# A change to a kernel

A Trainium2 kernel in raw Bass. Each change is traced through the code before it is run; then its result is given, and at the end why.

## The inputs

From the reference program:

~~~python
kernel_name = 'mk_xattn_ffn_d1_seqx_r2_58cb96'
~~~

The reference program's inputs, by name, type and shape:

~~~text
x: float32 [2, 2048, 512]
ctx_768: float32 [2, 77, 384]
L0_xattn_Wq: float32 [512, 512]
L0_xattn_bq: float32 [512]
L0_xattn_Wk: float32 [384, 512]
L0_xattn_bk: float32 [512]
L0_xattn_Wv: float32 [384, 512]
L0_xattn_bv: float32 [512]
L0_xattn_Wo: float32 [512, 512]
L0_xattn_bo: float32 [512]
L0_ffn_U1: float32 [512, 128]
L0_ffn_V1: float32 [128, 2048]
L0_ffn_b1: float32 [2048]
L0_ffn_U2: float32 [2048, 128]
L0_ffn_V2: float32 [128, 512]
L0_ffn_b2: float32 [512]
~~~

## The kernel

This version passes the check below. Parts that the changes do not touch are left out, as marked.

~~~python
import concourse.bass as bass
from concourse import mybir
from contextlib import ExitStack
F32 = mybir.dt.float32
F32R = mybir.dt.float32r
ALU = mybir.AluOpType
ACT = mybir.ActivationFunctionType
AX = mybir.AxisListType
P = 128
B, S, D = 2, 2048, 512
KV, CKV = 77, 384
H = 16
DH = D // H
GH = P // DH
G = H // GH
GW = GH * KV
HKV = H * KV
NCH = -(-HKV // P)
KD = D // P
KC = CKV // P
R, FF = 128, 2048
NFF = FF // P
EPS = 1e-5
CLAMP = 10000.0
SCALE = DH ** -0.5
PIECES = [(h, c) for h in range(H) for c in range(NCH) if c * P < (h + 1) * KV and (c + 1) * P > h * KV]
NP = len(PIECES)
TA = 256
NA = B * S // TA
TPB = S // P
TB = 512
UB = TB // P
NB = B * S // TB
def num(j, b, d=0):
    return 2 * j + (b + d)
def there(total, j, b, d):
    return not isinstance(j, int) or 0 <= 2 * j + b + d < total
def shift(j, b, d):
    return j + (b + d) // 2, (b + d) % 2
def is_block(n, j, b):
    return isinstance(j, int) and 2 * j + b == n
def until(eng, sem, value):
    if not isinstance(value, int) or value > 0:
        eng.wait_ge(sem, value)
def pairs(eng, total, body):
    head, tail = (2, 2) if total > 8 else (1, 1)
    for j in range(head):
        body(j)
    with eng.Fori(head, total // 2 - tail) as j:
        body(j)
    for j in range(total // 2 - tail, total // 2 + 1):
        body(j)
def xattn_ffn(nc, x, ctx, wq, bq, wk, bk, wv, bv, wo, bo, u1, v1, b1, u2, v2, b2, out):
    x_t = x.rearrange("b (t p) d -> (b t) p d", p=P)
    y_dram = nc.dram_tensor("y_between", [B * S, D], F32).ap()
# ... lines 56 to 59 left out
    with stack:
        def sb(name, shape, dt=F32):
            return stack.enter_context(nc.sbuf_tensor(name, shape, dt))
        def sem(name):
            return stack.enter_context(nc.semaphore(name))
# ... lines 65 to 75 left out
        hs = sb("hs_r", [P, 4, 2, TB], F32R)
# ... lines 77 to 81 left out
        q2t = qt_t[:, 4 * TB:6 * TB].rearrange("p (h t) -> p h t", h=2)
# ... lines 83 to 87 left out
        hg = ss[:, 0:4 * TB].rearrange("p (s t) -> p s t", s=4)
# ... lines 89 to 125 left out
        bank = [stack.enter_context(nc.psum_tensor(f"bank{i}", [P, 512], F32)) for i in range(4, 8)]
        ps_s = stack.enter_context(nc.psum_tensor("ps_s", [P, 4, 512], F32))
        B4, B5, B6, B7 = bank
# ... lines 129 to 135 left out
        in_wk, in_wv, in_wo, in_ctx = (sem(n) for n in ("in_wk", "in_wv", "in_wo", "in_ctx"))
        in_wq = [sem(f"in_wq{i}") for i in range(2)]
        in_bias, in_bv, in_bo, in_b2, bias_turned = (sem(n) for n in ("in_bias", "in_bv", "in_bo", "in_b2", "bias_turned"))
        in_ffn, v_placed = sem("in_ffn"), sem("v_placed")
        const_ready, zeroed = sem("const_ready"), sem("zeroed")
        ctx_turned, ctx_copied, k_full, v_full, k_copied, v_copied = (
            sem(n) for n in ("ctx_turned", "ctx_copied", "k_full", "v_full", "k_copied", "v_copied"))
        wq_hi, wq_lo, wq_lo_pool, wo_hi, wo_lo, kb_hi, kb_lo, pad_zero, bias_ready = (
            sem(n) for n in ("wq_hi", "wq_lo", "wq_lo_pool", "wo_hi", "wo_lo", "kb_hi", "kb_lo",
                             "pad_zero", "bias_ready"))
        stats_done, mv_done, var_done, rstd_done, z_done = (
            sem(n) for n in ("stats_done", "mv_done", "var_done", "rstd_done", "z_done"))
        zt_full, zt_hi, zt_lo, q_full, q_hi, q_lo = (
            sem(n) for n in ("zt_full", "zt_hi", "zt_lo", "q_full", "q_hi", "q_lo"))
        s_full, s_clip, s_max, s_sub, s_exp, s_sum, s_rec, s_norm = (
            sem(n) for n in ("s_full", "s_clip", "s_max", "s_sub", "s_exp", "s_sum", "s_rec", "s_norm"))
        pt_full, pt_copied, pv_full, ot_hi, ot_lo, o_full, xb_done, y_done = (
            sem(n) for n in ("pt_full", "pt_copied", "pv_full", "ot_hi", "ot_lo", "o_full",
                             "xb_done", "y_done"))
        ffn_hi = [sem(f"ffn_hi_{n}") for n in ("u1", "v1", "v2", "u2")]
        ffn_lo = [sem(f"ffn_lo_{n}") for n in ("u1", "v1", "v2", "u2")]
        in_y = [sem(f"in_y{i}") for i in range(2)]
        outs = [sem(f"outs{i}") for i in range(2)]
        stats2, mv2, var2, rstd2, z2_done, yb_done = (
            sem(n) for n in ("stats2", "mv2", "var2", "rstd2", "z2_done", "yb_done"))
        z2t_full, z2t_hi, z2t_lo, p1_full, p1_hi, p1_lo = (
            sem(n) for n in ("z2t_full", "z2t_hi", "z2t_lo", "p1_full", "p1_hi", "p1_lo"))
        h_full, h_gelu, h_hi, h_hi_act, h_lo, h_lo_pool, u2_done, q2_hi, q2_lo, o2_full, o2_done = (
            sem(n) for n in ("h_full", "h_gelu", "h_hi", "h_hi_act", "h_lo", "h_lo_pool", "u2_done", "q2_hi", "q2_lo",
                             "o2_full", "o2_done"))
        PASSES = ((0, 0), (0, 1), (1, 0))
        def tile_row(j, b, u):
            return 2 * j + (b * TPB + u)
        def piece_rows(h, c):
            first, end = max(h * KV, c * P), min((h + 1) * KV, (c + 1) * P)
            return first - c * P, first - h * KV, end - first
        block = stack.enter_context(nc.Block())
        def k_heads(b, part):
            for i in range(GH):
                p0 = i * DH
                yield (kblk[p0:p0 + DH, b, part, :, i * KV:(i + 1) * KV], kt_f[p0:p0 + DH, :, b, :])
        wq_half = lambda w, half: w[:, :, half * D // 2:(half + 1) * D // 2]
        TURNS, DOWNS = (4, 6, 8, 10), (5, 7, 9, 11)
        EARLY = 4
        def early(j, b, c):
            return is_block(0, j, b) and c < EARLY
        @block.sync
        def _(sp):
            def held(value):
                return value if isinstance(value, int) else sp.snap(value)
            def load_x(j, b):
                jj, bb = j, b
                for u in range(2):
                    k = 2 * bb + u
                    row = held(tile_row(jj, bb, u))
                    until(sp, z_done, 2 * (2 * jj + bb - 2) + u + 1)
                    sp.dma_start(xa[:, k, :], x_t[row, :, :]).then_inc(in_x[k], 16)
# ... lines 193 to 204 left out
            sp.wait_ge(zeroed, 2)
            for q, (h, c) in enumerate(PIECES):
                p0, kv0, n = piece_rows(h, c)
                sp.dma_start(vrows[p0:p0 + n, :, q, :],
# ... lines 209 to 211 left out
            def load_ffn():
                sp.wait_ge(k_full, 1)
                sp.dma_start(v1_f, v1).then_inc(in_ffn, 16)
                sp.dma_start(u2_f, u2.rearrange("(k p) n -> p k n", p=P)).then_inc(in_ffn, 16)
                sp.dma_start(u1_f, u1.rearrange("(k p) n -> p k n", p=P)).then_inc(in_ffn, 16)
                sp.dma_start(v2_f, v2).then_inc(in_ffn, 16)
            def load_y(j, b):
                at, used = held(j + b * (S // TB)), held(UB * (2 * j + b - 1))
                until(sp, z2_done, used)
                until(sp, yb_done, used)
                sp.dma_start(ya[b], y_b[at, :, :, :]).then_inc(in_y[b], 16)
            def body(j):
                for b in range(2):
                    if is_block(0, j, b):
                        sp.wait_ge(wo_lo, 1)
                    if is_block(3, j, b):
                        load_ffn()
                    if there(NA, j, b, 3) and not (is_block(0, j, b) or is_block(1, j, b)):
                        load_x(*shift(j, b, 3))
                    if is_block(NA - 2, j, b):
                        for k in range(2):
                            sp.wait_ge(y_out[k], 16 * (TB // TA))
                        sp.wait_ge(z_done, 2 * NA)
                        load_y(0, 0)
                    if is_block(NA, j, b):
                        for k in range(2, 4):
                            sp.wait_ge(y_out[k], 16 * (TB // TA))
                        sp.wait_ge(ffn_lo[1], 1)
                        load_y(0, 1)
                    if there(NA, j, b, -2):
                        for u in range(2):
                            k = 2 * b + u
                            row = held(tile_row(j - 1, b, u))
                            sp.wait_ge(y_done, 2 * num(j, b, -2) + u + 1)
                            sp.dma_start(y_t[row, :, :], xb[:, k, :]).then_inc(y_out[k], 16)
                    if there(NA, j, b, 0):
                        for u in range(2):
                            k = 2 * b + u
                            row = held(tile_row(j, b, u))
                            until(sp, y_out[k], 16 * j)
                            sp.dma_start(xb[:, k, :], x_t[row, :, :]).then_inc(in_xb[k], 16)
# ... lines 253 to 255 left out
            def body2(j):
                for b in range(2):
                    if there(NB, j, b, 2):
                        load_y(j + 1, b)
                    if there(NB, j, b, -1):
                        jj, bb = shift(j, b, -1)
                        for t in range(UB):
                            row = held(UB * jj + (bb * TPB + t))
                            sp.wait_ge(o2_done, UB * num(j, b, -1) + t + 1)
                            sp.dma_start(out_t[row, :, :], yb[bb][:, t, :])\
                              .then_inc(outs[bb], 16)
            pairs(sp, NB, body2)
            for b in range(2):
                sp.wait_ge(outs[b], 16 * UB * (NB // 2))
        @block.gpsimd
        def _(pool):
# ... lines 272 to 277 left out
            def rstd_of(j, b):
                n = 2 * j + b
                pool.wait_ge(mv_done, 2 * n + 2)
                until(pool, z_done, 2 * n - 2)
                pool.tensor_tensor(var_e[:, 2 * b:2 * b + 2], mv[:, 2 * b:2 * b + 2, 1], eps_c[:, 0:2],
                                   ALU.add).then_inc(var_done, 1)
                pool.wait_ge(var_done, n + 1)
                pool.tensor_tensor(rstd[:, 2 * b:2 * b + 2], var_e[:, 2 * b:2 * b + 2], mhalf[:, 0:2],
                                   ALU.pow).then_inc(rstd_done, 1)
# ... lines 287 to 290 left out
            pool.tensor_tensor(wq_half(wq_r[:, 1, :, :], 1), wq_half(wq_f, 1),
                               wq_half(wq_r[:, 0, :, :], 1).bitcast(F32), ALU.subtract).then_inc(wq_lo_pool, 1)
            rstd_of(0, 1)
            rstd_of(1, 0)
            pool.wait_ge(wo_hi, 1)
            pool.tensor_tensor(wo_r[:, 1, :, :], wo_f, wo_r[:, 0, :, :].bitcast(F32),
                               ALU.subtract).then_inc(wo_lo, 1)
            def heads(t, k):
                return t[:, k, 0:HKV].rearrange("p (h w) -> p h w", h=H)
            def subtract_max(j, b, u):
                k = 2 * b + u
                pool.wait_ge(s_max, 2 * num(j, b) + u + 1)
                pool.tensor_tensor(heads(sc, k), heads(sc, k),
                                   smax[:, k, :].unsqueeze(2).broadcast_to([P, H, KV]),
                                   ALU.subtract).then_inc(s_sub, 1)
            def normalise(j, b, u):
                k = 2 * b + u
                pool.wait_ge(s_rec, 2 * num(j, b) + u + 1)
                pool.tensor_tensor(heads(sc, k), heads(sc, k),
                                   rsum[:, k, :].unsqueeze(2).broadcast_to([P, H, KV]),
                                   ALU.mult).then_inc(s_norm, 1)
            def x_plus_bo(j, b, u):
                k = 2 * b + u
                if is_block(0, j, b) and u == 0:
                    pool.wait_ge(in_bo, 16)
                pool.wait_ge(in_xb[k], 16 * (j + 1))
                pool.tensor_tensor(xb[:, k, :], xb[:, k, :], bias_row[:, :], ALU.add).then_inc(xb_done, 1)
            def rstd2_of(j, b):
                n = 2 * j + b
                pool.wait_ge(mv2, UB * (n + 1))
                until(pool, z2_done, UB * n)
                pool.tensor_tensor(var_b[:, :, 0], mv_b[:, :, 1], eps_c[:, :], ALU.add).then_inc(var2, 1)
                pool.wait_ge(var2, n + 1)
                pool.tensor_tensor(rstd_b[:, :, 0], var_b[:, :, 0], mhalf[:, :], ALU.pow).then_inc(rstd2, 1)
            def body(j):
                for b in range(2):
                    if is_block(NA - 1, j, b):
                        rstd2_of(0, 0)
                    if there(NA, j, b, -1):
                        normalise(*shift(j, b, -1), 1)
                    if is_block(1, j, b):
                        rstd_of(1, 1)
                    if there(NA, j, b, 0):
                        subtract_max(j, b, 0)
                    if there(NA, j, b, -1):
                        x_plus_bo(*shift(j, b, -1), 0)
                        x_plus_bo(*shift(j, b, -1), 1)
                    if is_block(0, j, b):
                        normalise(0, 0, 0)
                    if there(NA, j, b, 0):
                        subtract_max(j, b, 1)
                        if not is_block(0, j, b):
                            normalise(j, b, 0)
                    if there(NA, j, b, 3) and not is_block(0, j, b):
                        rstd_of(*shift(j, b, 3))
            pairs(pool, NA, body)
            def y_plus_b2(j, b, t):
                if is_block(0, j, b) and t == 0:
                    pool.wait_ge(in_b2, 16)
                    pool.wait_ge(ffn_lo[3], 1)
                if is_block(1, j, b) and t == 0:
                    for k in range(4):
                        pool.wait_ge(y_out[k], 16 * (NA // 2))
                if t == 0:
                    pool.wait_ge(in_y[b], 16 * (j + 1))
                    until(pool, outs[b], 16 * UB * j)
                pool.tensor_tensor(yb[b][:, t, :], ya[b][:, t, :], bias_row[:, :], ALU.add).then_inc(yb_done, 1)
            for t in range(UB):
                y_plus_b2(0, 0, t)
            rstd2_of(0, 1)
            def body2(j):
                for b in range(2):
                    for c in range(NFF):
                        if c % 2 and there(NB, j, b, 0):
                            pool.wait_ge(h_hi_act, 8 * num(j, b) + c // 2 + 1)
                            pool.tensor_tensor(hs[:, c % 4, 1, :], hg[:, c % 4, :],
                                               hs[:, c % 4, 0, :].bitcast(F32), ALU.subtract)\
                                .then_inc(h_lo_pool, 1)
                        if c == 11 and there(NB, j, b, 2):
                            rstd2_of(j + 1, b)
                        if c in (12, 13, 14, 15) and there(NB, j, b, 1):
                            y_plus_b2(*shift(j, b, 1), c - 12)
            pairs(pool, NB, body2)
        @block.scalar
        def _(act):
            for row, v in ((0, bq), (G, bk), (2 * G, b1)):
                n = v.shape[0] // P
                act.dma_start(bias_f[row:row + n, :], v.rearrange("(g p) -> g p", p=P)).then_inc(in_bias, 16)
            act.dma_start(bias_row[:, :], bv.partition_broadcast(P)).then_inc(in_bv, 16)
            def turned_z(j, b):
                n = 2 * j + b
                for u in range(2):
                    bk_ = z_bank(j, b, u)
                    act.wait_ge(zt_full, 2 * n + u + 1)
                    act.activation(zt[:, 0, :, u * P:(u + 1) * P],
                                   bk_[:, :].rearrange("p (k t) -> p k t", k=KD), ACT.Copy).then_inc(zt_hi, 1)
            def q_high(j, b, half):
                n = 2 * j + b
                act.wait_ge(q_full, 2 * n + half + 1)
                for i in range(2):
                    g = 2 * half + i
                    hi = act.activation(qt[:, b, 0, g, :], B4[:, i * TA:(i + 1) * TA], ACT.Identity,
                                        bias=bq_c[:, g:g + 1])
                hi.then_inc(q_hi, 1)
            def k_high(b):
                for dst, src in k_heads(b, 0):
                    last = act.activation(dst, src, ACT.Copy)
                last.then_inc(kb_hi, 1)
            for half in range(2):
                act.wait_ge(in_wq[half], 16)
                act.activation(wq_half(wq_r[:, 0, :, :], half), wq_half(wq_f, half), ACT.Copy).then_inc(wq_hi, 1)
                if half == 0:
                    turned_z(0, 0)
# ... lines 404 to 409 left out
            act.wait_ge(in_wo, 16)
            act.activation(wo_r[:, 0, :, :], wo_f, ACT.Copy).then_inc(wo_hi, 1)
            q_high(0, 0, 1)
            turned_z(0, 1)
            def copy_probs(j, b, u, parts):
                s = 2 * (2 * j + b) + u
                for part in parts:
                    c0, bk_ = 4 * part, (B5, B6, B5)[part]
                    nch = min(4, NCH - c0)
                    act.wait_ge(pt_full, 3 * s + (part + 1))
                    act.activation(pt[:, c0:c0 + nch, u * P:(u + 1) * P],
                                   bk_[:, 0:nch * P].rearrange("p (c t) -> p c t", c=nch),
                                   ACT.Copy).then_inc(pt_copied, 1)
            def exponent(j, b, u):
                k = 2 * b + u
                act.wait_ge(s_sub, 2 * num(j, b) + u + 1)
                act.activation(sc[:, k, 0:HKV], sc[:, k, 0:HKV], ACT.Exp).then_inc(s_exp, 1)
            def heads_high(j, b):
                n = 2 * j + b
                for half, bk_ in ((0, B5), (1, B6)):
                    act.wait_ge(pv_full, 2 * n + half + 1)
                    act.activation(ot[:, 0, 2 * half:2 * half + 2, :],
                                   bk_[:, :].rearrange("p (g t) -> p g t", g=2), ACT.Copy).then_inc(ot_hi, 1)
            def ffn_high(i):
                hi, src = ((u1_r[:, 0, :, :], u1_f), (v1_r[:, 0, :], v1_f), (v2_r[:, 0, :], v2_f),
                           (u2_r[:, 0, :, :], u2_f))[i]
                act.activation(hi, src, ACT.Copy).then_inc(ffn_hi[i], 1)
            def turned_z2(j, b, t):
                act.wait_ge(z2t_full, UB * (2 * j + b) + t + 1)
                act.activation(z2t[:, 0, :, t * P:(t + 1) * P],
                               z2_bank(j, b, t).rearrange("p (k t) -> p k t", k=KD),
                               ACT.Copy).then_inc(z2t_hi, 1)
            def p1_high(j, b):
                act.wait_ge(p1_full, 2 * j + b + 1)
                act.activation(p1t[:, b, 0, :], p1_bank(j, b)[:, :], ACT.Copy).then_inc(p1_hi, 1)
            def body(j):
                for b in range(2):
                    before, after = there(NA, j, b, -1), there(NA, j, b, 1)
                    for u in range(2):
                        if before:
                            copy_probs(*shift(j, b, -1), u, (0, 1))
                        if is_block(NA, j, b) and u == 0:
                            p1_high(0, 0)
                        if after:
                            q_high(*shift(j, b, 1), u)
                        if before:
                            copy_probs(*shift(j, b, -1), u, (2,))
                        if u == 0 and is_block(0, j, b):
                            act.wait_ge(v_copied, 2)
                            act.dma_start(bias_row[:, :], bo.partition_broadcast(P)).then_inc(in_bo, 16)
                        if u == 0 and there(NA, j, b, 0):
                            exponent(j, b, 0)
                    if there(NA, j, b, 2):
                        turned_z(j + 1, b)
                    if is_block(NA - 2, j, b):
                        act.wait_ge(q_full, 2 * NA)
                        act.wait_ge(in_ffn, 4 * 16)
                        ffn_high(0)
                        ffn_high(2)
                        ffn_high(3)
                    if is_block(NA - 1, j, b):
                        turned_z2(0, 0, 0)
                        turned_z2(0, 0, 1)
                    if there(NA, j, b, 0):
                        exponent(j, b, 1)
                    if is_block(NA, j, b):
                        gelu(0, 0, 0)
                        gelu(0, 0, 1)
                        act.wait_ge(xb_done, 2 * NA)
                        act.dma_start(bias_row[:, :], b2.partition_broadcast(P)).then_inc(in_b2, 16)
                    if before:
                        heads_high(*shift(j, b, -1))
                    if is_block(NA, j, b):
                        gelu(0, 0, 2)
                        gelu(0, 0, 3)
                    if is_block(NA - 1, j, b):
                        turned_z2(0, 0, 2)
                        turned_z2(0, 0, 3)
                        act.wait_ge(s_full, 2 * NA)
                        ffn_high(1)
            def gelu(j, b, c):
                n = NFF * num(j, b) + c
                act.wait_ge(h_full, n + 1)
                if not isinstance(j, int) or n >= 4:
                    if c % 2:
                        act.wait_ge(h_lo_pool, 8 * num(j, b) + (c + 1) // 2 - 2)
                    else:
                        act.wait_ge(h_lo, 8 * num(j, b) + c // 2 - 1)
                act.activation(hg[:, c % 4, :], ps_s[:, c % 4, :], ACT.Gelu_apprx_tanh,
                               bias=b1_c[:, c:c + 1]).then_inc(h_gelu, 1)
            pairs(act, NA, body)
            def q2_high(j, b):
                act.wait_ge(u2_done, NFF * (2 * j + b + 1))
                act.activation(q2t[:, 0, :], (B4, B5)[b][:, :], ACT.Copy).then_inc(q2_hi, 1)
            def body2(j):
                for b in range(2):
                    for c in range(NFF):
                        if there(NB, j, b, 0):
                            n = NFF * num(j, b) + c
                            if not early(j, b, c):
                                gelu(j, b, c)
                            if c % 2:
                                if not isinstance(j, int) or n >= 4:
                                    act.wait_ge(u2_done, n - 3)
                                act.wait_ge(h_gelu, n + 1)
                                act.activation(hs[:, c % 4, 0, :], hg[:, c % 4, :], ACT.Copy)\
                                   .then_inc(h_hi_act, 1)
                        if c == 3 and there(NB, j, b, -1):
                            q2_high(*shift(j, b, -1))
                        if c in TURNS and there(NB, j, b, 1):
                            turned_z2(*shift(j, b, 1), TURNS.index(c))
                        if c == 13 and there(NB, j, b, 1):
                            p1_high(*shift(j, b, 1))
            pairs(act, NB, body2)
        @block.vector
        def _(dve):
            def norm_stats(j, b, u):
                k = 2 * b + u
                n = 2 * (2 * j + b) + u
                dve.wait_ge(in_x[k], 16 * (j + 1))
                until(dve, z_done, n - 3)
                dve.bn_stats(stats[:, k, :], xa[:, k, :]).then_inc(stats_done, 1)
                dve.wait_ge(stats_done, n + 1)
                dve.memset(stall[:, :], 0.0)
                dve.bn_aggr(mv[:, k, :], stats[:, k, :]).then_inc(mv_done, 1)
            def norm_z(j, b):
                n = 2 * j + b
                dve.wait_ge(rstd_done, n + 1)
                for u in range(2):
                    k = 2 * b + u
                    until(dve, zt_full, 2 * n + u - 1)
                    dve.tensor_scalar(z[:, u, :], xa[:, k, :], mv[:, k, 0:1], rstd[:, k:k + 1],
                                      ALU.subtract, ALU.mult).then_inc(z_done, 1)
            def turned_z(j, b):
                n = 2 * j + b
                for u in range(2):
                    bk_ = z_bank(j, b, u)
                    dve.wait_ge(zt_hi, 2 * n + u + 1)
                    dve.tensor_tensor(zt[:, 1, :, u * P:(u + 1) * P],
                                      bk_[:, :].rearrange("p (k t) -> p k t", k=KD),
                                      zt[:, 0, :, u * P:(u + 1) * P].bitcast(F32),
                                      ALU.subtract).then_inc(zt_lo, 1)
            def q_low(j, b, half):
                n = 2 * j + b
                dve.wait_ge(q_hi, 2 * n + half + 1)
                for i in range(2):
                    g = 2 * half + i
                    lo = dve.scalar_tensor_tensor(qt[:, b, 1, g, :], B4[:, i * TA:(i + 1) * TA],
                                                  bq_c[:, g:g + 1], qt[:, b, 0, g, :].bitcast(F32),
                                                  ALU.add, ALU.subtract)
                lo.then_inc(q_lo, 1)
            def k_low(b):
                dve.wait_ge(kb_hi, b + 1)
                for (dst, src), (hi, _) in zip(k_heads(b, 1), k_heads(b, 0)):
                    last = dve.tensor_tensor(dst, src, hi.bitcast(F32), ALU.subtract)
                last.then_inc(kb_lo, 1)
            def v_sum(b):
                dve.wait_ge(v_full, b + 1)
                dve.tensor_tensor(v_f[:, b, :], (B5, B7)[b][0:KV, :], bias_row[0:KV, :],
                                  ALU.add).then_inc(v_copied, 1)
            dve.wait_ge(ctx_turned, 1)
            dve.tensor_copy(once[:, 0:KC * B * KV], B7[:, 0:KC * B * KV]).then_inc(ctx_copied, 1)
            dve.wait_ge(bias_turned, 1)
            dve.tensor_copy(bias_c[:, :], B5[:, 0:2 * G + NFF]).then_inc(bias_ready, 1)
            norm_stats(0, 0, 0)
            norm_stats(0, 0, 1)
            norm_z(0, 0)
            dve.wait_ge(wq_hi, 1)
            dve.tensor_tensor(wq_half(wq_r[:, 1, :, :], 0), wq_half(wq_f, 0),
                              wq_half(wq_r[:, 0, :, :], 0).bitcast(F32), ALU.subtract).then_inc(wq_lo, 1)
            turned_z(0, 0)
            dve.wait_ge(k_full, 1)
# ... lines 582 to 599 left out
            def clip(j, b, u):
                k, s = 2 * b + u, 2 * (2 * j + b) + u
                dve.wait_ge(s_full, s + 1)
                until(dve, pt_full, 3 * (s - 3))
                dve.tensor_scalar(sc[:, k, 0:HKV].rearrange("p (g w) -> p g w", g=G), ps_s[:, :, 0:GW],
                                  CLAMP, -CLAMP, ALU.min, ALU.max).then_inc(s_clip, 1)
            def heads(k):
                return sc[:, k, 0:HKV].rearrange("p (h w) -> p h w", h=H)
            def maxima(j, b, u):
                k, s = 2 * b + u, 2 * (2 * j + b) + u
                dve.wait_ge(s_clip, s + 1)
                dve.tensor_reduce(smax[:, k, :], heads(k), AX.X, ALU.max).then_inc(s_max, 1)
            def sums(j, b, u):
                k, s = 2 * b + u, 2 * (2 * j + b) + u
                dve.wait_ge(s_exp, s + 1)
                dve.tensor_reduce(ssum[:, k, :], heads(k), AX.X, ALU.add).then_inc(s_sum, 1)
                dve.wait_ge(s_sum, s + 1)
                dve.reciprocal(rsum[:, k, :], ssum[:, k, :]).then_inc(s_rec, 1)
            def heads_low(j, b):
                n = 2 * j + b
                for half, bk_ in ((0, B5), (1, B6)):
                    dve.wait_ge(ot_hi, 2 * n + half + 1)
                    dve.tensor_tensor(ot[:, 1, 2 * half:2 * half + 2, :],
                                      bk_[:, :].rearrange("p (g t) -> p g t", g=2),
                                      ot[:, 0, 2 * half:2 * half + 2, :].bitcast(F32),
                                      ALU.subtract).then_inc(ot_lo, 1)
            def y_sum(j, b, u):
                k, s = 2 * b + u, 2 * (2 * j + b) + u
                dve.wait_ge(o_full, s + 1)
                dve.wait_ge(xb_done, s + 1)
                dve.tensor_tensor(xb[:, k, :], B7[:, :], xb[:, k, :], ALU.add).then_inc(y_done, 1)
            def ffn_low(i):
                dve.wait_ge(ffn_hi[i], 1)
                lo, src, hi = ((u1_r[:, 1, :, :], u1_f, u1_r[:, 0, :, :]), (v1_r[:, 1, :], v1_f, v1_r[:, 0, :]),
                               (v2_r[:, 1, :], v2_f, v2_r[:, 0, :]), (u2_r[:, 1, :, :], u2_f, u2_r[:, 0, :, :]))[i]
                dve.tensor_tensor(lo, src, hi.bitcast(F32), ALU.subtract).then_inc(ffn_lo[i], 1)
            def norm_stats2(j, b, t):
                n = UB * (2 * j + b) + t
                dve.wait_ge(in_y[b], 16 * (j + 1))
                dve.bn_stats(stats_b[:, t, :], ya[b][:, t, :]).then_inc(stats2, 1)
                dve.wait_ge(stats2, n + 1)
                dve.memset(stall[:, :], 0.0)
                dve.bn_aggr(mv_b[:, t, :], stats_b[:, t, :]).then_inc(mv2, 1)
            def norm_z2(j, b, t):
                n = 2 * j + b
                dve.wait_ge(rstd2, n + 1)
                until(dve, z2t_full, UB * (n - 1) + t + 1)
                dve.tensor_scalar(z2[:, t, :], ya[b][:, t, :], mv_b[:, t, 0:1], rstd_b[:, t, :],
                                  ALU.subtract, ALU.mult).then_inc(z2_done, 1)
            def turned_z2(j, b, t):
                dve.wait_ge(z2t_hi, UB * (2 * j + b) + t + 1)
                dve.tensor_tensor(z2t[:, 1, :, t * P:(t + 1) * P],
                                  z2_bank(j, b, t).rearrange("p (k t) -> p k t", k=KD),
                                  z2t[:, 0, :, t * P:(t + 1) * P].bitcast(F32),
                                  ALU.subtract).then_inc(z2t_lo, 1)
            def p1_low(j, b):
                dve.wait_ge(p1_hi, 2 * j + b + 1)
                dve.tensor_tensor(p1t[:, b, 1, :], p1_bank(j, b)[:, :], p1t[:, b, 0, :].bitcast(F32),
                                  ALU.subtract).then_inc(p1_lo, 1)
            def h_split(j, b, c):
                n = NFF * num(j, b) + c
                dve.wait_ge(h_gelu, n + 1)
                if not isinstance(j, int) or n >= 4:
                    dve.wait_ge(u2_done, n - 3)
                dve.tensor_copy(hs[:, c % 4, 0, :], hg[:, c % 4, :]).then_inc(h_hi, 1)
                dve.wait_ge(h_hi, 8 * num(j, b) + c // 2 + 1)
                dve.tensor_tensor(hs[:, c % 4, 1, :], hg[:, c % 4, :],
                                  hs[:, c % 4, 0, :].bitcast(F32), ALU.subtract).then_inc(h_lo, 1)
            def first_blocks():
                clip(0, 0, 0)
# ... lines 670 to 695 left out
                sums(0, 1, 1)
                heads_low(0, 0)
            def body(j):
                if isinstance(j, int) and j == 0:
                    first_blocks()
                    return
                for b in range(2):
                    here, before, after = there(NA, j, b, 0), there(NA, j, b, -1), there(NA, j, b, 1)
                    for u in range(2):
                        if here:
                            clip(j, b, u)
                            maxima(j, b, u)
                        if u == 1 and here:
                            sums(j, b, 0)
                        if after:
                            q_low(*shift(j, b, 1), u)
                        if u == 0 and there(NA, j, b, 2):
                            norm_z(j + 1, b)
                        if is_block(NA, j, b) and u == 0:
                            p1_low(0, 0)
                            ffn_low(2)
                            ffn_low(3)
                        if there(NA, j, b, -2):
                            y_sum(j - 1, b, u)
                        if is_block(NA + 1, j, b) and u == 0:
                            h_split(0, 0, 2)
                        if is_block(NA - 2, j, b):
                            norm_stats2(0, 0, u)
                        if there(NA, j, b, 3):
                            norm_stats(*shift(j, b, 3), u)
                        if u == 0 and is_block(NA - 1, j, b):
                            for t in range(UB):
                                norm_z2(0, 0, t)
                    if there(NA, j, b, 2):
                        turned_z(j + 1, b)
                    if is_block(NA - 1, j, b):
                        turned_z2(0, 0, 0)
                        turned_z2(0, 0, 1)
                    if here:
                        sums(j, b, 1)
                    if is_block(NA, j, b):
                        for t in range(UB):
                            norm_stats2(0, 1, t)
                    if before:
                        heads_low(*shift(j, b, -1))
                    if is_block(NA - 2, j, b):
                        norm_stats2(0, 0, 2)
                        norm_stats2(0, 0, 3)
                        ffn_low(0)
                    if is_block(NA - 1, j, b):
                        turned_z2(0, 0, 2)
                        turned_z2(0, 0, 3)
                        ffn_low(1)
                    if is_block(NA, j, b):
                        h_split(0, 0, 0)
            pairs(dve, NA, body)
            def q2_low(j, b):
                dve.wait_ge(q2_hi, 2 * j + b + 1)
                dve.tensor_tensor(q2t[:, 1, :], (B4, B5)[b][:, :], q2t[:, 0, :].bitcast(F32),
                                  ALU.subtract).then_inc(q2_lo, 1)
            def out_sum(j, b, t):
                n = UB * (2 * j + b) + t
                dve.wait_ge(o2_full, n + 1)
                dve.wait_ge(yb_done, n + 1)
                dve.tensor_tensor(yb[b][:, t, :], o2_bank(j, b, t), yb[b][:, t, :],
                                  ALU.add).then_inc(o2_done, 1)
            for t in range(UB):
                norm_z2(0, 1, t)
            def body2(j):
                for b in range(2):
                    for c in range(NFF):
                        if there(NB, j, b, 0):
                            if c % 2 == 0 and not early(j, b, c):
                                h_split(j, b, c)
                        if c == 3 and there(NB, j, b, -1):
                            q2_low(*shift(j, b, -1))
                        if c in TURNS and there(NB, j, b, 1):
                            turned_z2(*shift(j, b, 1), TURNS.index(c))
                        if c in DOWNS and there(NB, j, b, -1):
                            out_sum(*shift(j, b, -1), DOWNS.index(c))
                        if c in (7, 8, 9, 10) and there(NB, j, b, 2):
                            norm_stats2(j + 1, b, c - 7)
                        if c in (12, 13, 14, 15) and there(NB, j, b, 2):
                            norm_z2(j + 1, b, c - 12)
                        if c == 13 and there(NB, j, b, 1):
                            p1_low(*shift(j, b, 1))
            pairs(dve, NB, body2)
        @block.tensor
        def _(pe):
            def product(ps, lhs, rhs, first=True, last=True):
                for i, (a, c) in enumerate(PASSES):
                    mm = pe.matmul(ps, lhs(a), rhs(c), start=first and i == 0,
                                   stop=last and i == len(PASSES) - 1)
                return mm
            def turn_z(j, b):
                n = 2 * j + b
# ... lines 792 to 823 left out
            def scores(j, b, u):
                n = 2 * j + b
                pe.wait_ge(q_lo, 2 * n + 2)
                until(pe, s_clip, 2 * n + u)
                for g in range(G):
                    last = product(ps_s[:, g, 0:GW], lambda a: qt[:, b, a, g, u * P:(u + 1) * P],
                                   lambda a: kblk[:, b, a, g, :])
                last.then_inc(s_full, 1)
            def turn_probs(j, b, u, parts):
                k, n = 2 * b + u, 2 * j + b
# ... lines 834 to 855 left out
            def value_steps(g):
                mine = [[(q, c) for q, (hh, c) in enumerate(PIECES) if hh == h]
                        for h in range(g * GH, (g + 1) * GH)]
                for k in range(max(len(m) for m in mine)):
                    for head, m in enumerate(mine):
                        if k < len(m):
                            yield head, *m[k], k == 0, k == len(m) - 1
            def weigh_values(j, b):
                n = 2 * j + b
                pe.wait_ge(pt_copied, 6 * n + 6)
                for half, bk_ in ((0, B5), (1, B6)):
                    if half and (not isinstance(j, int) or n + 3 < NA):
                        pe.wait_ge(zt_lo, 2 * (n + 3) + 1)
                    for i in range(2):
                        for head, q, c, first, final in value_steps(2 * half + i):
                            d0 = head * DH
                            last = pe.matmul(bk_[d0:d0 + DH, i * TA:(i + 1) * TA], vrows[:, b, q, :],
                                             pt[:, c, :], start=first, stop=final)
                    last.then_inc(pv_full, 1)
            def project_out(j, b, u):
                n = 2 * j + b
                pe.wait_ge(ot_lo, 2 * n + 2)
                until(pe, y_done, 2 * n + u)
                for k in range(KD):
                    last = product(B7[:, :], lambda a: ot[:, a, k, u * P:(u + 1) * P],
                                   lambda a: wo_r[:, a, k, :], k == 0, k == KD - 1)
                last.then_inc(o_full, 1)
            def turn_z2(j, b, t):
                n = 2 * j + b
                pe.wait_ge(z2_done, UB * n + t + 1)
                if is_block(0, j, b):
                    until(pe, z2t_lo, t - 1)
                elif t == 0:
                    until(pe, p1_lo, n)
                else:
                    pe.wait_ge(z2t_lo, UB * n + t)
                for k in range(KD):
                    last = pe.transpose(z2_bank(j, b, t)[:, k * P:(k + 1) * P], z2[:, t, k * P:(k + 1) * P],
                                        ident[:, :])
                last.then_inc(z2t_full, 1)
            def project_u1(j, b):
                n = 2 * j + b
                pe.wait_ge(z2t_lo, UB * (n + 1))
                for k in range(KD):
                    last = product(p1_bank(j, b)[:, :], lambda a: u1_r[:, a, k, :], lambda a: z2t[:, a, k, :],
                                   k == 0, k == KD - 1)
                last.then_inc(p1_full, 1)
            def v_product(b):
                for k in range(KC):
                    last = pe.matmul((B5, B7)[b][0:KV, :], ctxt_f[:, k, b, :], wv_f[:, k, :],
                                     start=k == 0, stop=k == KC - 1)
                last.then_inc(v_full, 1)
            def keep_warm(n):
                for i in range(n):
                    pe.transpose(B6[:, 0:P], ident[:, :], ident[:, :])
# ... lines 911 to 938 left out
            turn_z(0, 1)
            pe.wait_ge(kb_lo, 1)
            def hidden(j, b, c):
                n = 2 * j + b
                if c == 0:
                    pe.wait_ge(p1_lo, n + 1)
                if not isinstance(j, int) or NFF * n + c >= 4:
                    pe.wait_ge(h_gelu, NFF * n + c - 3)
                product(ps_s[:, c % 4, :], lambda a: v1_r[:, a, c * P:(c + 1) * P],
                        lambda a: p1t[:, b, a, :]).then_inc(h_full, 1)
            def project_u2(j, b, c):
                n = 2 * j + b
                if c % 2:
                    pe.wait_ge(h_lo_pool, 8 * n + (c + 1) // 2)
                else:
                    pe.wait_ge(h_lo, 8 * n + c // 2 + 1)
                if c == 0:
                    until(pe, q2_lo, n - 1)
                product((B4, B5)[b][:, :], lambda a: u2_r[:, a, c, :], lambda a: hs[:, c % 4, a, :],
                        c == 0, c == NFF - 1).then_inc(u2_done, 1)
            def body(j):
                for b in range(2):
                    here, before, after = there(NA, j, b, 0), there(NA, j, b, -1), there(NA, j, b, 1)
                    for u in range(2):
                        if is_block(1, j, b) and u == 0:
                            pe.wait_ge(kb_lo, 2)
                        if here:
                            scores(j, b, u)
                        if is_block(0, j, b) and u == 0:
                            v_product(1)
                        if before:
                            if isinstance(j, int) and num(j, b, -1) == 0 and u == 0:
                                pe.wait_ge(pad_zero, 1)
                            turn_probs(*shift(j, b, -1), u, (0, 1))
                        if is_block(NA, j, b) and u == 0:
                            pe.wait_ge(ffn_lo[0], 1)
                            project_u1(0, 0)
                            pe.wait_ge(ffn_lo[1], 1)
                        if is_block(NA, j, b) and u == 1:
                            hidden(0, 0, 1)
                        if after:
                            project_q(*shift(j, b, 1), u)
                        if before:
                            turn_probs(*shift(j, b, -1), u, (2,))
                        if there(NA, j, b, -2):
                            if isinstance(j, int) and num(j, b, -2) == 0 and u == 0:
                                pe.wait_ge(wo_lo, 1)
                                pe.wait_ge(zt_lo, 8)
                            project_out(j - 1, b, u)
                        if is_block(NA, j, b) and u == 0:
                            hidden(0, 0, 0)
                        if is_block(NA + 1, j, b) and u == 0:
                            pe.wait_ge(ffn_lo[3], 1)
                            project_u2(0, 0, 0)
                    if there(NA, j, b, 2):
                        turn_z(j + 1, b)
                    if is_block(NA - 1, j, b):
                        pe.wait_ge(s_clip, 2 * NA)
                        turn_z2(0, 0, 0)
                        turn_z2(0, 0, 1)
                    if before:
                        if is_block(1, j, b):
                            pe.wait_ge(v_placed, 16 * NP)
                        weigh_values(*shift(j, b, -1))
                    if is_block(NA - 1, j, b):
                        turn_z2(0, 0, 2)
                        turn_z2(0, 0, 3)
                    if is_block(NA, j, b):
                        hidden(0, 0, 2)
                        hidden(0, 0, 3)
            pairs(pe, NA, body)
            def project_v2(j, b, t):
                n = 2 * j + b
                pe.wait_ge(q2_lo, n + 1)
                if is_block(0, j, b) and t == 0:
                    pe.wait_ge(ffn_lo[2], 1)
                    pe.wait_ge(y_done, 2 * NA)
                if not is_block(NB - 1, j, b) or t == 0:
                    until(pe, o2_done, UB * n + t)
                product(o2_bank(j, b, t), lambda a: q2t[:, a, t * P:(t + 1) * P],
                        lambda a: v2_r[:, a, :]).then_inc(o2_full, 1)
            def body2(j):
                for b in range(2):
                    for c in range(NFF):
                        if there(NB, j, b, 0) and not early(j, b, c):
                            hidden(j, b, c)
                        if c >= 3 and there(NB, j, b, 0) and not (is_block(0, j, b) and c == 3):
                            project_u2(j, b, c - 3)
                        if c < 3 and there(NB, j, b, -1):
                            project_u2(*shift(j, b, -1), NFF + c - 3)
                        if c in TURNS and there(NB, j, b, 1):
                            turn_z2(*shift(j, b, 1), TURNS.index(c))
                        if c in DOWNS and there(NB, j, b, -1):
                            project_v2(*shift(j, b, -1), DOWNS.index(c))
                        if c == 12 and there(NB, j, b, 1):
                            project_u1(*shift(j, b, 1))
            pairs(pe, NB, body2)
_NAMES = ["x", "ctx_768", "L0_xattn_Wq", "L0_xattn_bq", "L0_xattn_Wk", "L0_xattn_bk", "L0_xattn_Wv",
          "L0_xattn_bv", "L0_xattn_Wo", "L0_xattn_bo", "L0_ffn_U1", "L0_ffn_V1", "L0_ffn_b1",
          "L0_ffn_U2", "L0_ffn_V2", "L0_ffn_b2"]
def kernel(**inputs):
# ... lines 1040 to 1044 left out
    for name in _NAMES:
        a = np.ascontiguousarray(inputs[name])
        arrays[f"in_{name}"] = a
        args.append(nc.dram_tensor(f"in_{name}", a.shape, mybir.dt.from_np(a.dtype), kind="ExternalInput").ap())
    out = nc.dram_tensor("out", inputs["x"].shape, F32, kind="ExternalOutput").ap()
# ... lines 1050 to 1053 left out
~~~

## The check

Each version is built for the chip and then run in the instruction-level simulator with its race detector on. The run must end, and the outputs must be finite and agree with the reference within bounds. A version can fail by a data race, a semaphore race, a deadlock, NaN or inf, wrong values, a read of memory that it has not written, or a refusal by the build. The simulator fills memory that was never written with NaN and refuses most reads of bytes that still belong to an earlier tile.

## Change 1, to the kernel above

~~~diff
--- before.py
+++ after.py
@@ -160,8 +160,8 @@
             sem(n) for n in ("stats2", "mv2", "var2", "rstd2", "z2_done", "yb_done"))
         z2t_full, z2t_hi, z2t_lo, p1_full, p1_hi, p1_lo = (
             sem(n) for n in ("z2t_full", "z2t_hi", "z2t_lo", "p1_full", "p1_hi", "p1_lo"))
-        h_full, h_gelu, h_hi, h_hi_act, h_lo, h_lo_pool, u2_done, q2_hi, q2_lo, o2_full, o2_done = (
-            sem(n) for n in ("h_full", "h_gelu", "h_hi", "h_hi_act", "h_lo", "h_lo_pool", "u2_done", "q2_hi", "q2_lo",
+        h_full, h_gelu, h_hi, h_hi_odd, h_lo, h_lo_odd, u2_done, q2_hi, q2_lo, o2_full, o2_done = (
+            sem(n) for n in ("h_full", "h_gelu", "h_hi", "h_hi_odd", "h_lo", "h_lo_odd", "u2_done", "q2_hi", "q2_lo",
                              "o2_full", "o2_done"))
         PASSES = ((0, 0), (0, 1), (1, 0))
         def tile_row(j, b, u):
@@ -177,6 +177,11 @@
         wq_half = lambda w, half: w[:, :, half * D // 2:(half + 1) * D // 2]
         TURNS, DOWNS = (4, 6, 8, 10), (5, 7, 9, 11)
         EARLY = 4
+        def final(j, b, c):
+            return is_block(NB - 1, j, b) and c == NFF - 1
+        def q2_halves(j, b):
+            n = 2 if is_block(NB - 1, j, b) else 1
+            return [slice(i * TB // n, (i + 1) * TB // n) for i in range(n)]
         def early(j, b, c):
             return is_block(0, j, b) and c < EARLY
         @block.sync
@@ -324,14 +329,14 @@
                 pool.tensor_tensor(rstd_b[:, :, 0], var_b[:, :, 0], mhalf[:, :], ALU.pow).then_inc(rstd2, 1)
             def body(j):
                 for b in range(2):
-                    if is_block(NA - 1, j, b):
-                        rstd2_of(0, 0)
                     if there(NA, j, b, -1):
                         normalise(*shift(j, b, -1), 1)
                     if is_block(1, j, b):
                         rstd_of(1, 1)
                     if there(NA, j, b, 0):
                         subtract_max(j, b, 0)
+                    if is_block(NA - 1, j, b):
+                        rstd2_of(0, 0)
                     if there(NA, j, b, -1):
                         x_plus_bo(*shift(j, b, -1), 0)
                         x_plus_bo(*shift(j, b, -1), 1)
@@ -361,11 +366,11 @@
             def body2(j):
                 for b in range(2):
                     for c in range(NFF):
-                        if c % 2 and there(NB, j, b, 0):
-                            pool.wait_ge(h_hi_act, 8 * num(j, b) + c // 2 + 1)
+                        if c % 2 and there(NB, j, b, 0) and not final(j, b, c):
+                            pool.wait_ge(h_hi_odd, 8 * num(j, b) + c // 2 + 1)
                             pool.tensor_tensor(hs[:, c % 4, 1, :], hg[:, c % 4, :],
                                                hs[:, c % 4, 0, :].bitcast(F32), ALU.subtract)\
-                                .then_inc(h_lo_pool, 1)
+                                .then_inc(h_lo_odd, 1)
                         if c == 11 and there(NB, j, b, 2):
                             rstd2_of(j + 1, b)
                         if c in (12, 13, 14, 15) and there(NB, j, b, 1):
@@ -449,6 +454,8 @@
                         if before:
                             copy_probs(*shift(j, b, -1), u, (0, 1))
                         if is_block(NA, j, b) and u == 0:
+                            act.wait_ge(s_full, 2 * NA)
+                            ffn_high(1)
                             p1_high(0, 0)
                         if after:
                             q_high(*shift(j, b, 1), u)
@@ -485,14 +492,12 @@
                     if is_block(NA - 1, j, b):
                         turned_z2(0, 0, 2)
                         turned_z2(0, 0, 3)
-                        act.wait_ge(s_full, 2 * NA)
-                        ffn_high(1)
             def gelu(j, b, c):
                 n = NFF * num(j, b) + c
                 act.wait_ge(h_full, n + 1)
                 if not isinstance(j, int) or n >= 4:
                     if c % 2:
-                        act.wait_ge(h_lo_pool, 8 * num(j, b) + (c + 1) // 2 - 2)
+                        act.wait_ge(h_lo_odd, 8 * num(j, b) + (c + 1) // 2 - 2)
                     else:
                         act.wait_ge(h_lo, 8 * num(j, b) + c // 2 - 1)
                 act.activation(hg[:, c % 4, :], ps_s[:, c % 4, :], ACT.Gelu_apprx_tanh,
@@ -500,7 +505,8 @@
             pairs(act, NA, body)
             def q2_high(j, b):
                 act.wait_ge(u2_done, NFF * (2 * j + b + 1))
-                act.activation(q2t[:, 0, :], (B4, B5)[b][:, :], ACT.Copy).then_inc(q2_hi, 1)
+                for part in q2_halves(j, b):
+                    act.activation(q2t[:, 0, part], (B4, B5)[b][:, part], ACT.Copy).then_inc(q2_hi, 1)
             def body2(j):
                 for b in range(2):
                     for c in range(NFF):
@@ -513,7 +519,7 @@
                                     act.wait_ge(u2_done, n - 3)
                                 act.wait_ge(h_gelu, n + 1)
                                 act.activation(hs[:, c % 4, 0, :], hg[:, c % 4, :], ACT.Copy)\
-                                   .then_inc(h_hi_act, 1)
+                                   .then_inc(h_hi_odd, 1)
                         if c == 3 and there(NB, j, b, -1):
                             q2_high(*shift(j, b, -1))
                         if c in TURNS and there(NB, j, b, 1):
@@ -705,6 +711,9 @@
                         if here:
                             clip(j, b, u)
                             maxima(j, b, u)
+                        if u == 1 and is_block(NA - 1, j, b):
+                            for t in range(UB):
+                                norm_z2(0, 0, t)
                         if u == 1 and here:
                             sums(j, b, 0)
                         if after:
@@ -712,6 +721,7 @@
                         if u == 0 and there(NA, j, b, 2):
                             norm_z(j + 1, b)
                         if is_block(NA, j, b) and u == 0:
+                            ffn_low(1)
                             p1_low(0, 0)
                             ffn_low(2)
                             ffn_low(3)
@@ -723,9 +733,6 @@
                             norm_stats2(0, 0, u)
                         if there(NA, j, b, 3):
                             norm_stats(*shift(j, b, 3), u)
-                        if u == 0 and is_block(NA - 1, j, b):
-                            for t in range(UB):
-                                norm_z2(0, 0, t)
                     if there(NA, j, b, 2):
                         turned_z(j + 1, b)
                     if is_block(NA - 1, j, b):
@@ -745,14 +752,14 @@
                     if is_block(NA - 1, j, b):
                         turned_z2(0, 0, 2)
                         turned_z2(0, 0, 3)
-                        ffn_low(1)
                     if is_block(NA, j, b):
                         h_split(0, 0, 0)
             pairs(dve, NA, body)
             def q2_low(j, b):
-                dve.wait_ge(q2_hi, 2 * j + b + 1)
-                dve.tensor_tensor(q2t[:, 1, :], (B4, B5)[b][:, :], q2t[:, 0, :].bitcast(F32),
-                                  ALU.subtract).then_inc(q2_lo, 1)
+                for i, part in enumerate(q2_halves(j, b)):
+                    dve.wait_ge(q2_hi, 2 * j + b + (i + 1))
+                    dve.tensor_tensor(q2t[:, 1, part], (B4, B5)[b][:, part], q2t[:, 0, part].bitcast(F32),
+                                      ALU.subtract).then_inc(q2_lo, 1)
             def out_sum(j, b, t):
                 n = UB * (2 * j + b) + t
                 dve.wait_ge(o2_full, n + 1)
@@ -767,6 +774,11 @@
                         if there(NB, j, b, 0):
                             if c % 2 == 0 and not early(j, b, c):
                                 h_split(j, b, c)
+                        if there(NB, j, b, 0) and final(j, b, c):
+                            dve.wait_ge(h_hi_odd, 8 * NB)
+                            dve.tensor_tensor(hs[:, c % 4, 1, :], hg[:, c % 4, :],
+                                              hs[:, c % 4, 0, :].bitcast(F32), ALU.subtract)\
+                               .then_inc(h_lo_odd, 1)
                         if c == 3 and there(NB, j, b, -1):
                             q2_low(*shift(j, b, -1))
                         if c in TURNS and there(NB, j, b, 1):
@@ -949,7 +961,7 @@
             def project_u2(j, b, c):
                 n = 2 * j + b
                 if c % 2:
-                    pe.wait_ge(h_lo_pool, 8 * n + (c + 1) // 2)
+                    pe.wait_ge(h_lo_odd, 8 * n + (c + 1) // 2)
                 else:
                     pe.wait_ge(h_lo, 8 * n + c // 2 + 1)
                 if c == 0:
@@ -1009,7 +1021,7 @@
             pairs(pe, NA, body)
             def project_v2(j, b, t):
                 n = 2 * j + b
-                pe.wait_ge(q2_lo, n + 1)
+                pe.wait_ge(q2_lo, n + 1 + t * len(q2_halves(j, b)) // UB)
                 if is_block(0, j, b) and t == 0:
                     pe.wait_ge(ffn_lo[2], 1)
                     pe.wait_ge(y_done, 2 * NA)
~~~

### Trace

1. Hunks in order.
 - h_hi_act and h_lo_pool become h_hi_odd and h_lo_odd.
 - New helpers final and q2_halves.
 - Pool: rstd2_of(0, 0) goes after subtract_max in block NA-1.
 - Pool: the odd-c subtract into hs[:, c % 4, 1, :] is skipped when final.
 - ACT: ffn_high(1), with its s_full wait, moves from the end of block 15 to the start of block 16.
 - ACT: the gelu wait is renamed; q2_high works in parts of B4/B5 and q2t; the odd copy increments h_hi_odd.
 - DVE: norm_z2(0, 0, t) moves to u == 1 of block 15; ffn_low(1) moves to block 16 before p1_low.
 - DVE: q2_low works in parts; a new subtract for the final chunk increments h_lo_odd.
 - PE: project_u2 waits on h_lo_odd; project_v2's q2_lo value now depends on t.

2. Constants: NA = 4096/256 = 16, NB = 8, NFF = 16, UB = 4. For NB = 8, pairs uses head and tail 1: body2(0), Fori over 1 and 2, then body2(3) and body2(4). Block 7 is j = 3, b = 1, with integer j. `final` is therefore true exactly at (3, 1, 15). `shift(4, 0, -1)` gives (3, 1), so q2_halves returns two slices there and one for symbolic j. The indices are right.

3. Can the later rstd2_of(0, 0) and norm_z2 deadlock? The pool first needs s_rec >= 30 for normalise(14, 1), from DVE sums(14, 1) in block 14, and s_max >= 31, from maxima(15, 0). mv2 >= 4 comes from block 14's norm_stats2. DVE now reaches norm_z2 after clip(15, 1), which needs s_full >= 32; PE issues scores(15, 1) before its own `pe.wait_ge(s_clip, 2 * NA)` and turn_z2. ACT issues exponent(15, 0) before turned_z2(0, 0, 0), so sums(15, 0) is not stuck behind it. PE project_out(13, 1) needs y_done >= 27, from y_sum(13, 0) at u == 0. No cycle appears among the printed waits.

4. Does moving ffn_high(1) and ffn_low(1) strand somebody? ACT block 16 does copy_probs(15, 0, (0, 1)), waits s_full 32, then ffn_high(1), and only then p1_high. PE does project_u1(0, 0), which needs ffn_lo[0] and z2t_lo 4 from block 15, and then waits ffn_lo[1]. DVE block 16 starts with ffn_low(1), before p1_low. SP's load_y(0, 1) still waits ffn_lo[1], and the norm_stats2(0, 1, t) that needs it comes later on DVE than ffn_low(1). The s_full wait travels with the write. hidden's first read of v1_r is behind ffn_lo[1]. This order holds.

5. Data side of the final chunk. ACT's copy for n = 127 writes hs[:, 3, 0, :] after u2_done >= 124, which covers chunk 11, the last user of slot 3. DVE waits `h_hi_odd, 8 * NB` = 64, which that copy alone can complete, since ACT is the only engine that increments it. DVE then writes hs[:, 3, 1, :]. PE reads slot 3 for c = 15 at h_lo_odd >= 8*7 + 8 = 64. The total on h_lo_odd is 63 from the pool plus 1 from DVE = 64. The bytes of chunk 15 are covered when all 64 have arrived.

6. Is the order of those increments fixed, now that two engines raise h_lo_odd? The pool raises it from 62 to 63 for chunk 13. PE for chunk 13 waits 8*7 + 14//2 = 63, meaning "pool finished chunk 13". The DVE increment for chunk 15 could supply the 63rd count unless something holds it until the pool's chunk 13 is done.
 - DVE's wait: h_hi_odd >= 64, raised by ACT's copy of chunk 15.
 - That copy waits u2_done >= 127 - 3 = 124, so project_u2 through c = 11, and h_gelu >= 128.
 - gelu(15) waits h_full >= 128 and h_lo_odd >= 56 + 16//2 - 2 = 62, which is the pool's chunk 11.
 - hidden(15) waits h_gelu >= 112 + 15 - 3 = 124, so chunk 11's gelu.
 - DVE's preceding h_split(14) waits h_gelu 127 and u2_done 123.
 None of these mentions the pool's chunk 13.

7. Does an indirect chain reach it? Chunk 13's pool subtract starts at h_hi_odd >= 63, raised by ACT's copy of chunk 13. ACT goes on to chunks 14 and 15 without waiting on the pool for 13. Project_u2(12), which PE issues at c = 15 of block 7, depends on h_lo, an even count from DVE. So with the pool's chunk 13 still running, h_lo_odd stands at 62, DVE may raise it to 63, and PE's wait for chunk 13 passes while hs[:, 1, 1, :] is incomplete. The Trainium skill's big-picture page states that the engines run independently and meet only through semaphores, so in-order issue on each queue closes nothing here. The wait for 63 can be met by either engine's increment.
 For contrast, the old code had one incrementer on this semaphore, hence its count named a particular chunk.

8. Does the symmetric wait for 62 or 64 suffer? At 62 DVE cannot have fired, because ACT's chunk 15 gelu itself needs 62. At 64 both increments are needed. Only 63 is ambiguous.

9. q2 halves: block 7 raises q2_hi from 7 to 8 and 9; DVE waits 3*2+1+1 = 8, then 9. project_v2 waits 8 + t*2//4: 8, 8, 9, 9, and t*P columns 0..255 lie in the first half. The counts are right. But ACT reads B5[:, 256:512] for the second part while DVE, released at q2_hi 8, reads B5[:, 0:256]. The PSUM page counts two engines reading one bank and quadrant together as a collision, disjoint columns included. This is a second concern; whether the checker reports a read beside a read is not settled by the code. Which banks o2_bank names is left out.

10. Weighing: the moved normalisation and V1 work closes. The shared h_lo_odd is unordered on every schedule and is reached before block 7's q2 step, since q2_high needs u2_done 128 and thus chunk 13's product. The forecast is a semaphore race at the wait for 63, with the B5 bank overlap as the next candidate.

Verdict before the run: it fails with a semaphore race (chance of passing: 17 in 100).

### Result

The version failed with a semaphore race.

~~~text
SemaphoreRace: DVE (I-3469) increments semaphore 198:h_lo_odd from 63 to 64 and is not ordered after PE (I-6648)'s wait for it >= 63, which can be met by Pool (I-981) (incremented it to 63) and also by this update: on hardware the wait may pass after either.
~~~

## Trying a fix

Steps 6 and 7 found it: DVE's final subtract raises h_lo_odd from 63 to 64, unordered against Pool's increment to 63 and PE's wait for 63 before chunk 13. The DVE increment must follow Pool's; a DVE wait supplies that and keeps the moved subtract.

~~~diff
--- before.py
+++ after.py
@@ -777,4 +777,5 @@
                         if there(NB, j, b, 0) and final(j, b, c):
                             dve.wait_ge(h_hi_odd, 8 * NB)
+                            dve.wait_ge(h_lo_odd, 8 * NB - 1)
                             dve.tensor_tensor(hs[:, c % 4, 1, :], hg[:, c % 4, :],
                                               hs[:, c % 4, 0, :].bitcast(F32), ALU.subtract)\
~~~

Only Pool can supply the first 63 counts, so DVE's increment comes after the one that completes PE's wait. Pool's chunk 13 needs ACT's 63rd h_hi_odd count and nothing from DVE's final subtract, so no cycle appears. What remains is the split q2 step: its counts 8 and 9 agree, but ACT and DVE may read B5 together, and o2_bank is left out, so a product might meet the second half's reads. Chance of passing: 82 in 100.

The patched version failed with a data race.

~~~text
PsumBankConflict: PSUM bank conflict (core 0): DVE READ(bank5) and the earlier Activation READ(bank5) both use PSUM bank 1, partitions 0-31, and nothing orders them: the earlier instruction is Activation instruction #518 and engine DVE is only synchronized with Activation instructions through #517. Two engines may not access one 2048-byte PSUM bank within the same 32-partition quadrant at the same time, reads included and whether or not their bytes overlap (here partitions 0-127 on Activation and 0-127 on DVE): the bank is one single-ported RAM per partition and the hardware does not arbitrate. On trn2 the NEFF runs to completion and NRT reports TRAINIUM_NC_ERROR_TYPE_PSUM_COLLISION (NRT_EXEC_COMPLETED_WITH_ERR, code 1004), a colliding read can return corrupted data and a colliding Activation or DVE write is mostly dropped; measured for every pairing of a PE write, an Activation read or write and a DVE read or write in one block, clean across quadrants and across banks. Order the two with a semaphore wait, or put them on different banks. (neuron-cc's scheduler fences such pairs, in a
~~~

### A second try, on top of the first

The h_lo_odd fault is gone; a second one that it hid now shows, raised as a possibility in step 9. The message is cut after "in a". ACT #517 must be the first-half read of bank5, that is B5, in q2_high, and #518 the second-half read. The first raises q2_hi from 7 to 8, which releases DVE's first read in q2_low while ACT reads B5[:, 256:512]. Disjoint columns do not help: both reads use the same bank and quadrants. The change's split in q2_halves set it off, because one increment per bank became two. ACT's second read has to follow DVE's first. q2_lo >= 8 says so, and DVE's second read already follows ACT's through q2_hi 9. Making DVE wait for 9 first would also serve, but this order still lets the first half finish before the second begins.

~~~diff
--- before.py
+++ after.py
@@ -506,5 +506,7 @@
             def q2_high(j, b):
                 act.wait_ge(u2_done, NFF * (2 * j + b + 1))
-                for part in q2_halves(j, b):
+                for i, part in enumerate(q2_halves(j, b)):
+                    if i:
+                        act.wait_ge(q2_lo, 2 * j + b + i)
                     act.activation(q2t[:, 0, part], (B4, B5)[b][:, part], ACT.Copy).then_inc(q2_hi, 1)
             def body2(j):
~~~

In block 7 the reads of B5 now alternate: ACT, DVE, ACT, DVE. The new wait is for 6 + 1 + 1 = 8, supplied by DVE's first half, which needs only q2_hi 8, so no cycle forms. Other blocks have one part and no new wait. DVE's increment to 9 follows ACT's second read, hence that wait. The remaining risk is o2_bank, left out: PE starts at q2_lo 8 and must not write B5 while its second half is read. Chance of passing: 85 in 100.

The patched version passed the check.

The run confirms that both orders satisfy the check; the patched version was not run on a chip. The patches cure both faults. DVE's last odd subtract gives up its freedom to overtake Pool's chunk 13, and block 7 gives up ACT's second read of B5 beside DVE's first. The split stays, and project_v2 may still start at q2_lo 8. The moves of steps 3 and 4 ran with the rest. Both forecasts' doubt about o2_bank rested on left-out lines.

## Why change 1 failed

Where every increment is 1, as here, a wait for a count names one event only if every increment it did not count is ordered after the wait or after the increments it counted. Until the change, `h_lo_odd` (then `h_lo_pool`) was raised by the pool alone, whose queue order supplied that.

The second fault falls under the PSUM page's rule: two engines may not access one bank and quadrant together, reads included. Before the change, q2_high made one read of the whole bank and its increment released DVE's, so the two reads could not meet.

On a chip, if DVE finished first, PE could read `hs[:, 1, 1, :]` before pool had written it: the code's waits allow it and the skill's overview page says engines synchronize only through semaphores (not run).

The trace in hindsight. The forecast was right. Steps 6 and 7 decided it, and the counts 62, 63, 64 and 124 recount correctly.

Step 10 holds too: the order is missing on every schedule, though wrong data would need DVE to finish before pool.

Step 9's B5 doubt was sound and its counts 8 and 9 hold. It left open whether the checker reports a read beside a read; the first try's run answered that it does, once the semaphore fault was gone.

Steps 3 and 4 rested partly on left-out lines (most of `turn_probs`). The patched version keeps those moves and passes.

To carry over. When part of a counted series moves to another engine, check, for each wait on an earlier count, that the moved increment is ordered after that wait or after the increments it counts; otherwise that wait no longer names one event. A wait for the earlier counts before the moved increment, or a separate semaphore, keeps the meaning. When one handover of a PSUM bank between two engines is split in two by columns, order the first reader's later part against the second reader's earlier one.
